# A change to a kernel

A Trainium2 kernel in Tile for eight cores. Each change is traced through the code before it is run; then its result is given, and at the end why.

## The inputs

From the reference program:

~~~python
kernel_name = 'mk_adj_preln_d1_adj_r2_3937d6'
_drawn_inputs = setup_float32
def setup_float32(seed: int=0):
    np.random.seed(seed)
    _w = jnp.asarray
    def _rec_inputs():
        import jax
        import jax.numpy as jnp
        _gk = jax.random.key(0)
        x = 7.22e-05 + 1 * jax.random.normal(jax.random.fold_in(_gk, 1), (8, 2048, 128), jnp.float32)
        _a = jax.random.bernoulli(jax.random.fold_in(_gk, 2), 0.000976562, (2048, 2048))
        _a = jnp.logical_or(_a, jnp.swapaxes(_a, -1, -2))
        _a = jnp.logical_or(_a, jnp.eye(2048, dtype=bool))
        _af = _a.astype(jnp.float32)
        _af = _af * jax.random.uniform(jax.random.fold_in(_gk, 3), (2048, 2048), jnp.float32, 0.05, 0.119748)
        adj = _af
        return (x, adj)
    x, adj = _rec_inputs()
    def _L0_gnn_setup():
        import jax, jax.numpy as jnp
        import numpy as np
        B, N, F_IN, F_OUT = (8, 2048, 128, 128)
        key = jax.random.key(0)
        k1, k2, k3 = jax.random.split(key, 3)
        H = jax.random.normal(k1, (B, N, F_IN), dtype=jnp.float32)
        W = jax.random.normal(k2, (F_IN, F_OUT), dtype=jnp.float32) * (1.0 / np.sqrt(F_IN))
        A = jax.random.normal(k3, (N, N), dtype=jnp.float32) * (1.414 * np.sqrt(2.0 / (N + N)))
        return {'H': H, 'W': W, 'A': A}
    _L0_gnn_all = _L0_gnn_setup()
    _L0_gnn_in = {k: v for k, v in _L0_gnn_all.items() if k in ('W',)}
    del _L0_gnn_all
    return {'x': x, 'adj': adj, 'L0_gnn_W': _L0_gnn_in['W']}
def setup_float32(seed=0):
    import zlib
    import numpy as np
    out = dict(_drawn_inputs(seed))
    spreads = {}
    factors = {}
    for name, (base, spread) in spreads.items():
        noise = np.random.default_rng([zlib.crc32(name.encode()), seed]).standard_normal(out[name].shape)
        drawn = base * np.exp(spread * noise) if base else spread * noise
        out[name] = jnp.asarray(drawn.astype(out[name].dtype))
    for name, factor in factors.items():
        out[name] = (out[name] * factor).astype(out[name].dtype)
    return out
def setup_inputs():
    return {k: jnp.asarray(v).astype(jnp.bfloat16) for k, v in setup_float32(0).items()}
~~~

## The kernel

This version passes the check below.

~~~python
from concourse import bass, mybir
from concourse.libnrt import ArmIdentity, get_dma_mask_from_physical
from concourse.masks import make_identity
F32 = mybir.dt.float32
BF = mybir.dt.bfloat16
ALU = mybir.AluOpType
ACT = mybir.ActivationFunctionType
AX = mybir.AxisListType
ET = mybir.EngineType
B, N, F = 8, 2048, 128
NR = 8
NB = N // NR
T = 16
EPS = 1e-5
N_ARMS = 512
WARM1 = 20
WARM2 = 12
TINY = 2e-35
def input_shard_spec():
    return {"x": (None, ("core_a", "core_b", "hbm"), None)}
def _chip_of(arm):
    base = arm.logical - arm.logical % 8
    chip = {}
    for k in range(N_ARMS):
        a = ArmIdentity(k, n=N_ARMS)
        if base <= a.logical < base + 8 and a.node_id_4 == arm.node_id_4:
            chip[a.logical - base] = a.pa
    assert len(chip) == 8 and all(p.rid == arm.pa.rid for p in chip.values())
    return chip
def _plan():
    plan = {}
    for k in range(N_ARMS):
        arm = ArmIdentity(k, n=N_ARMS)
        chip = _chip_of(arm)
        masks = {r: get_dma_mask_from_physical(chip[r].phys, chip[0].phys) for r in range(1, NR)}
        plan[arm.logical, arm.node_id_4] = (arm.logical % 8, chip[0], masks)
    return plan
PLAN = _plan()
def kernel(tc, ins, outs):
    nc = tc.nc
    x, adj, W = ins["x"], ins["adj"], ins["L0_gnn_W"]
    out = outs[0]
    from contextlib import ExitStack
    with ExitStack() as st:
        pool = st.enter_context(tc.sbuf_pool(name="sb", bufs=1))
        psa = st.enter_context(tc.psum_pool(name="psa", bufs=6))
        psb = st.enter_context(tc.psum_pool(name="psb", bufs=2))
        tmpp = st.enter_context(tc.sbuf_pool(name="tmpp", bufs=3))
        def bank():
            return psa.tile([128, 512], F32, name="bank")
        def side():
            return psb.tile([128, 512], F32, name="side")
        H = [pool.tile([128, T, F], BF, name=f"H{b}") for b in range(B)]
        G = [pool.tile([128, NR, 2 * F], BF, name=f"G{b}") for b in range(B - 1)]
        O = [pool.tile([128, 2 * F], BF, name=f"O{b}") for b in range(B - 1)]
        G7 = [tc.dram_tile([NR, 128, F], BF, name=f"G7{h}") for h in range(2)]
        O7 = [pool.tile([128, F], BF, name=f"O7{h}") for h in range(2)]
        PA = pool.tile([128, NR, T], F32, name="PA")
        tcc = st.enter_context(
            tc.collective(
                replica_groups=[list(range(8))],
                shared_outs=[h[:] for h in H] + [g[:] for g in G] + [g[:, :, :] for g in G7] + [PA[:]],
                sems=20,
            )
        )
        sem_d, sem_lh, sem_lo = tcc.sems[17:20]
        xs = pool.tile([128, B, 2, F], BF, name="xs")
        xf = xs[:].rearrange("p b j f -> p b (j f)")
        xv = x[:, :, :].rearrange("b (p j) f -> p b (j f)", j=2)
        for k in range(2):
            nc.scalar.dma_start(out=xf[:, 2 * k : 2 * k + 2, :], in_=xv[:, 2 * k : 2 * k + 2, :])
        w = pool.tile([F, F], BF, name="w")
        nc.scalar.dma_start(out=w[:], in_=W[:, :])
        p_sp = nc.sync.partition_id()
        p_dve = nc.vector.partition_id()
        acol = pool.tile([128, T, NB], BF, name="acol")
        arow = [pool.tile([128, N], BF, name=f"arow{i}") for i in range(2)]
        acol_src = adj[:, bass.ds(p_sp * NB, NB)].rearrange("(p t) n -> p t n", t=T)
        for i in range(2):
            nc.sync.dma_start(out=arow[i][:], in_=adj[bass.ds(p_sp * NB + 128 * i, 128), :])
        CUTS = tuple(range(0, T + 2, 2))
        for lo, hi in zip(CUTS, CUTS[1:]):
            nc.sync.dma_start(out=acol[:, lo:hi, :], in_=acol_src[:, lo:hi, :])
        nc.sync.dma_start(out=xf[:, 4:8, :], in_=xv[:, 4:8, :])
        st.enter_context(tc.manual_schedule(engines={ET.DVE, ET.PE, ET.Activation, ET.Pool}))
        ident = pool.tile([128, 128], BF, name="ident")
        make_identity(nc, ident[:])
        junk = pool.tile([128, 256], BF, name="junk")
        nc.vector.memset(junk[:], 0.0)
        def warm(n, ps):
            for _ in range(n):
                nc.tensor.matmul(ps[:, 0:NB], junk[:, 0:128], junk[:], start=True, stop=True)
        epst = pool.tile([128, 1], F32, name="epst")
        nc.vector.memset(epst[:], EPS)
        tiny = pool.tile([128, 1], F32, name="tiny")
        nc.vector.memset(tiny[:], TINY)
        dummy = pool.tile([128, 1], F32, name="dummy")
        nc.scalar.activation(out=dummy[:], in_=epst[:], func=ACT.Sqrt)
        sel = pool.tile([128, NB], BF, name="sel")
        nc.vector.tensor_copy(
            out=sel[:].rearrange("k (q t) -> k q t", t=T),
            in_=ident[:, bass.ds(p_dve * 16, 16)].unsqueeze(2).to_broadcast([128, 16, T]),
        )
        neg = pool.tile([128, 8], F32, name="neg")
        nc.vector.tensor_reduce(
            out=neg[:], in_=ident[:].rearrange("p (q e) -> p e q", e=8), axis=AX.X, op=ALU.add, negate=True
        )
        neg7 = pool.tile([128, T], F32, name="neg7")
        nc.vector.tensor_reduce(
            out=neg7[:], in_=ident[:].rearrange("p (q t) -> p t q", t=T), axis=AX.X, op=ALU.add, negate=True
        )
        x7 = pool.tile([128, 2, F], BF, name="x7")
        hw7 = pool.tile([128, 2, F], BF, name="hw7")
        warm(WARM1, side())
        stt = pool.tile([128, 2 * B, 6], F32, name="stats")
        small = {n: pool.tile([128, 2 * B], F32, name=n) for n in ("mean", "df", "v4", "rs")}
        c = pool.tile([128, B, 2, F], BF, name="c")
        cT = pool.tile([128, B, NB], BF, name="cT")
        hw = pool.tile([128, B, 2, F], BF, name="hw")
        def stats(b, j):
            nc.vector.bn_stats(out=stt[:, 2 * b + j, :], in_=xs[:, b, j, :])
        def moments(b, stage):
            mean, df, v4, _ = [small[n][:, 2 * b : 2 * b + 4] for n in ("mean", "df", "v4", "rs")]
            q = stt[:, 2 * b : 2 * b + 4, :]
            if stage == 0:
                nc.vector.tensor_tensor(out=df, in0=q[:, :, 1], in1=q[:, :, 4], op=ALU.subtract)
                nc.vector.tensor_tensor(out=v4, in0=q[:, :, 2], in1=q[:, :, 5], op=ALU.add)
                nc.vector.tensor_tensor(out=mean, in0=q[:, :, 1], in1=q[:, :, 4], op=ALU.add)
            elif stage == 1:
                nc.vector.tensor_tensor(out=df, in0=df, in1=df, op=ALU.mult)
                nc.vector.tensor_scalar(out=mean, in0=mean, scalar1=-0.5, scalar2=None, op0=ALU.mult)
            else:
                nc.vector.scalar_tensor_tensor(out=v4, in0=v4, scalar=4.0 / F, in1=df, op0=ALU.mult, op1=ALU.add)
        def deviation(b):
            v4 = small["v4"][:, 2 * b : 2 * b + 4]
            nc.scalar.activation(out=v4, in_=v4, func=ACT.Sqrt, bias=epst[:], scale=0.25)
        def inverse(b):
            nc.vector.reciprocal(out=small["rs"][:, 2 * b : 2 * b + 4], in_=small["v4"][:, 2 * b : 2 * b + 4])
        def normalize(b, j, eng):
            k = 2 * b + j
            eng.tensor_scalar(
                out=c[:, b, j, :], in0=xs[:, b, j, :], scalar1=small["mean"][:, k : k + 1],
                scalar2=small["rs"][:, k : k + 1], op0=ALU.add, op1=ALU.mult,
            )
        def center(b, j):
            k = 2 * b + j
            nc.vector.tensor_scalar(
                out=c[:, b, j, :], in0=xs[:, b, j, :], scalar1=small["mean"][:, k : k + 1], scalar2=0.0,
                op0=ALU.add, op1=ALU.max,
            )
        def flip(b0):
            ps = side()
            for k in range(4):
                nc.tensor.matmul(
                    ps[:, 128 * k : 128 * k + 128], c[:, b0 + k // 2, k % 2, :], ident[:], start=True, stop=True
                )
            return ps
        def rectify(b, ps, k):
            nc.scalar.activation(
                out=cT[:, b, :].rearrange("f (p j) -> f j p", j=2),
                in_=ps[:, NB * k : NB * k + NB].rearrange("f (j p) -> f j p", j=2), func=ACT.Relu,
            )
        def own(b, j):
            return cT[:, b, :].rearrange("f (p j) -> f j p", j=2)[:, j, :]
        def times_w(b, ps, k):
            for j in range(2):
                o = NB * k + 128 * j
                nc.tensor.matmul(ps[:, o : o + 128], own(b, j), w[:], start=True, stop=True)
        def scale_hw(b0, ps):
            for k in range(4):
                b, j = b0 + k // 2, k % 2
                rs = small["rs"][:, 2 * b + j : 2 * b + j + 1]
                src = ps[k // 2][:, 128 * j : 128 * j + 128]
                if k < 2:
                    nc.scalar.activation(out=hw[:, b, j, :], in_=src, func=ACT.Copy, scale=rs)
                else:
                    nc.vector.tensor_scalar(out=hw[:, b, j, :], in0=src, scalar1=rs, scalar2=None, op0=ALU.mult)
        def keep_hw(b, ps, k):
            nc.scalar.copy(out=hw[:, b, :, :], in_=ps[:, NB * k : NB * k + NB].rearrange("p (j f) -> p j f", j=2))
        def send_h(b):
            inc = tcc.remote_dma_broadcast_einops(
                H[b][:], hw[:, b, :, :], remote_sem=tcc.sems[b], local_sem=sem_lh,
                repeat="R (q e) j f -> S (R q) (e j) f", sizes={"e": 8, "j": 2},
            )
            tcc.wait_inc(tcc.sems[b], inc, acquire=[H[b][:]])
        S = pool.tile([128, T, NB], BF, name="S")
        P = pool.tile([128, T], F32, name="P")
        PAIRS = [(0, 2), (2, 4), (4, 6), (6, 8), (8, 10), (10, 12), (12, 13), (13, 14), (14, 15), (15, 16)]
        banks = {}
        def rows(i, g):
            lo, hi = PAIRS[g]
            if i == 0:
                banks[g] = side() if g in (6, 7) else bank()
            art = arow[i][:].rearrange("p (m t) -> p m t", t=T)
            for t in range(lo, hi):
                o = NB * (t - lo) + 128 * i
                nc.tensor.matmul(
                    banks[g][:, o : o + 128], art[:, :, t], ident[:], start=(i == 0 and t == lo), stop=False
                )
        def cols(g, act):
            lo, hi = PAIRS[g]
            ps = banks[g]
            nc.tensor.matmul(ps[:, 0 : NB * (hi - lo)], ident[:], acol[:, lo:hi, :], start=False, stop=True)
            for t in range(lo, hi):
                src = ps[:, NB * (t - lo) : NB * (t - lo) + NB]
                if act:
                    nc.scalar.activation(out=S[:, t, :], in_=src, func=ACT.Relu, accum_out=P[:, t : t + 1])
                else:
                    nc.vector.tensor_scalar(
                        out=S[:, t, :], in0=src, scalar1=0.0, scalar2=0.0, op0=ALU.max, op1=ALU.add,
                        accum_out=P[:, t : t + 1],
                    )
        for b, j in ((0, 0), (0, 1), (1, 0), (1, 1)):
            stats(b, j)
        moments(0, 0)
        stats(2, 0)
        moments(0, 1)
        moments(0, 2)
        deviation(0)
        for b in (0, 1):
            for j in range(2):
                center(b, j)
        inverse(0)
        stats(2, 1)
        stats(3, 0)
        stats(3, 1)
        f0 = flip(0)
        rectify(0, f0, 0)
        rectify(1, f0, 1)
        for g in range(4):
            rows(0, g)
        g01 = [side(), side()]
        for b in range(2):
            times_w(b, g01[b], 0)
        for k in range(3):
            moments(2, k)
        scale_hw(0, g01)
        deviation(2)
        inverse(2)
        for b in (2, 3):
            for j in range(2):
                normalize(b, j, nc.gpsimd)
        send_h(0)
        for g in range(4, 6):
            rows(0, g)
        for g in range(3):
            rows(1, g)
        cols(0, False)
        rows(1, 3)
        cols(1, True)
        for g in range(4, 6):
            rows(1, g)
        cols(2, False)
        for i in range(2):
            rows(i, 6)
        cols(3, True)
        for i in range(2):
            rows(i, 7)
        cols(4, False)
        cols(5, True)
        for i in range(2):
            rows(i, 8)
        cols(6, False)
        cols(7, False)
        for i in range(2):
            rows(i, 9)
        cols(8, True)
        cols(9, False)
        f2 = flip(2)
        rectify(2, f2, 0)
        rectify(3, f2, 1)
        g2 = side()
        spare = bank()
        warm(3, spare)
        times_w(2, g2, 0)
        warm(1, spare)
        times_w(3, g2, 1)
        keep_hw(2, g2, 0)
        keep_hw(3, g2, 1)
        pinc = tcc.remote_dma_broadcast_einops(
            PA[:], P[:], remote_sem=sem_d, local_sem=sem_lh, repeat="R p t -> S p R t",
        )
        tcc.wait_inc(sem_d, pinc, acquire=[PA[:]])
        send_h(1)
        send_h(2)
        send_h(3)
        for b, j in ((4, 0), (4, 1), (5, 0), (5, 1)):
            stats(b, j)
        moments(4, 0)
        warm(WARM2, spare)
        dsum = pool.tile([128, T], F32, name="dsum")
        dl = pool.tile([128, T], F32, name="dl")
        nc.vector.tensor_reduce(out=dsum[:], in_=PA[:].rearrange("p r t -> p t r"), axis=AX.X, op=ALU.add)
        nc.scalar.activation(out=dsum[:], in_=dsum[:], func=ACT.Sqrt, bias=tiny[:])
        moments(4, 1)
        moments(4, 2)
        stats(6, 0)
        for lo, hi in ((0, 3), (3, T)):
            nc.vector.reciprocal(out=dl[:, lo:hi], in_=dsum[:, lo:hi])
        deviation(4)
        y = {}
        def product(b, j, t):
            if t == 0:
                y[b, j] = bank()
            nc.tensor.matmul(
                y[b, j][:, 0:F], L[t][:].rearrange("k (p j) -> k j p", j=2)[:, j, :], H[b][:, t, :],
                start=(t == 0), stop=(t == T - 1),
            )
        nd = pool.tile([128, 2], F32, name="nd")
        nd7 = pool.tile([128, 2], F32, name="nd7")
        dd = pool.tile([128, 2, T], BF, name="dd")
        def split_degrees():
            nc.vector.tensor_copy(out=dd[:, 0, :], in_=dl[:])
            nc.vector.tensor_tensor(out=dd[:, 1, :], in0=dl[:], in1=dd[:, 0, :], op=ALU.subtract)
        def own_degrees():
            ps = bank()
            rhs = dd[:].rearrange("k a t -> k (a t)")
            nc.tensor.matmul(
                ps[:, 0 : 2 * T], sel[:].rearrange("k (p j) -> k j p", j=2)[:, 0, :], rhs, start=True, stop=True
            )
            for h in range(2):
                o = 2 * T * (h + 1)
                nc.tensor.matmul(
                    ps[:, o : o + 2 * T], sel[:, 128 * h : 128 * h + 128], rhs, start=True, stop=True
                )
            pick = pool.tile([128, 2, 2, 8], F32, name="pick")
            pick7 = pool.tile([128, 2, 2, T], F32, name="pick7")
            for a in range(2):
                nc.vector.tensor_tensor(
                    out=pick[:, :, a, :], in0=ps[:, T * a : T * a + T].rearrange("p (e j) -> p j e", j=2),
                    in1=neg[:].unsqueeze(1).to_broadcast([128, 2, 8]), op=ALU.mult,
                )
            nc.vector.tensor_reduce(out=nd[:], in_=pick[:].rearrange("p j a e -> p j (a e)"), axis=AX.X, op=ALU.add)
            nc.vector.tensor_tensor(
                out=pick7[:].rearrange("p h a t -> p (h a) t"),
                in0=ps[:, 2 * T : 6 * T].rearrange("p (h t) -> p h t", t=T),
                in1=neg7[:].unsqueeze(1).to_broadcast([128, 4, T]), op=ALU.mult,
            )
            nc.vector.tensor_reduce(out=nd7[:], in_=pick7[:].rearrange("p h a t -> p h (a t)"), axis=AX.X, op=ALU.add)
        def last_hw():
            ps = side()
            for h in range(2):
                nc.tensor.matmul(
                    ps[:, F * h : F * h + F], cT[:, B - 1, 128 * h : 128 * h + 128], w[:], start=True, stop=True
                )
            nc.scalar.copy(out=hw7[:], in_=ps[:, 0 : 2 * F].rearrange("p (h f) -> p h f", h=2))
        outv = out[:, :, :].rearrange("b (r p j) f -> b p r (j f)", r=NR, j=2)
        tmps = {}
        def post(b, j):
            if b not in tmps:
                tmps[b] = tmpp.tile([128, 2, F], F32, name="tmp")
            nc.vector.scalar_tensor_tensor(
                out=tmps[b][:, j, :], in0=y[b, j][:, 0:F], scalar=nd[:, j : j + 1], in1=hw[:, b, j, :],
                op0=ALU.mult, op1=ALU.add,
            )
        def close(b, js):
            lo, hi = js
            nc.vector.scalar_tensor_tensor(
                out=O[b][:, F * lo : F * hi], in0=tmps[b][:, lo:hi, :].rearrange("p j f -> p (j f)"), scalar=0.0,
                in1=xf[:, b, F * lo : F * hi], op0=ALU.max, op1=ALU.add,
            )
        def keep(b):
            nc.scalar.dma_start(out=outv[b, :, 0, :], in_=O[b][:])
        def gather(b):
            sem = tcc.sems[B + b]
            for arm in tc.SwitchCoreId([ET.Pool, ET.SP], n=N_ARMS):
                rank, root, masks = PLAN[arm.logical, arm.node_id_4]
                if rank == 0:
                    tcc.wait_inc(sem, sum(m.bit_count() for m in masks.values()), acquire=[G[b][:]])
                    nc.sync.dma_start(out=outv[b, :, 1:, :], in_=G[b][:, 1:, :])
                else:
                    tcc.remote_dma(
                        G[b][:, rank, :], O[b][:], remote_sem=sem, local_sem=sem_lo,
                        pid=root.pnc, routing_id=root.rid, dma_engine_mask=masks[rank],
                    )
        out7 = out[B - 1].rearrange("(r h m) f -> r h m f", r=NR, h=2)
        outg = out[B - 1].rearrange("(r h m) f -> h r (m f)", r=NR, h=2)
        def half(h):
            yh = bank()
            for t in range(T):
                nc.tensor.matmul(
                    yh[:, 0:F], L[t][:, 128 * h : 128 * h + 128],
                    H[B - 1][:, t, :], start=(t == 0), stop=(t == T - 1),
                )
            return yh
        def finish_half(h, yh):
            tmp = tmpp.tile([128, F], F32, name="tmp7")
            nc.vector.scalar_tensor_tensor(
                out=tmp[:], in0=yh[:, 0:F], scalar=nd7[:, h : h + 1], in1=hw7[:, h, :], op0=ALU.mult, op1=ALU.add,
            )
            nc.vector.scalar_tensor_tensor(
                out=O7[h][:], in0=tmp[:], scalar=0.0, in1=x7[:, h, :], op0=ALU.max, op1=ALU.add,
            )
        def keep_half(h):
            nc.scalar.dma_start(out=out7[0, h], in_=O7[h][:])
        def gather_half(h):
            sem = tcc.sems[2 * B - 1 + h]
            for arm in tc.SwitchCoreId([ET.Pool, ET.SP], n=N_ARMS):
                rank, root, masks = PLAN[arm.logical, arm.node_id_4]
                if rank == 0:
                    tcc.wait_inc(sem, sum(m.bit_count() for m in masks.values()), acquire=[G7[h][:, :, :]])
                    nc.sync.dma_start(out=outg[h, 1:, :], in_=G7[h][1:, :, :].rearrange("r m f -> r (m f)"))
                else:
                    tcc.remote_dma(
                        G7[h][rank, :, :], O7[h][:], remote_sem=sem, local_sem=sem_lo,
                        pid=root.pnc, routing_id=root.rid, dma_engine_mask=masks[rank],
                    )
                    if h == 1:
                        tcc.wait_inc(
                            sem_lo, (B + 1) * masks[rank].bit_count(),
                            acquire_for_writing=[o[:] for o in O + O7], block_collective=True,
                        )
        def finish(b):
            post(b, 0)
            post(b, 1)
            close(b, (0, 2))
        def batch(b):
            for t in range(T):
                for j in range(2):
                    product(b, j, t)
        L = [pool.tile([128, NB], BF, name=f"L{t}") for t in range(T)]
        for t in range(T):
            if t in (3, 6, 9, 12, 15):
                nc.scalar.activation(out=L[t][:], in_=S[:, t, :], func=ACT.Copy, scale=dl[:, t : t + 1])
            else:
                nc.vector.tensor_scalar(
                    out=L[t][:], in0=S[:, t, :], scalar1=dl[:, t : t + 1], scalar2=None, op0=ALU.mult
                )
            for j in range(2):
                product(0, j, t)
            if t == 0:
                inverse(4)
                for b in (4, 5):
                    for j in range(2):
                        normalize(b, j, nc.gpsimd)
            if t == 14:
                f4 = flip(4)
        g4 = side()
        for b in (4, 5):
            rectify(b, f4, b - 4)
        nc.scalar.dma_start(out=x7[:], in_=x[B - 1].rearrange("(h m) f -> m h f", h=2))
        split_degrees()
        stats(6, 1)
        stats(7, 0)
        stats(7, 1)
        for k in range(3):
            moments(6, k)
        for t in range(T):
            if t == 1:
                times_w(4, g4, 0)
                keep_hw(4, g4, 0)
                send_h(4)
            if t == 3:
                times_w(5, g4, 1)
                keep_hw(5, g4, 1)
                deviation(6)
                send_h(5)
            if t == 4:
                own_degrees()
                inverse(6)
                for j in range(2):
                    normalize(6, j, nc.vector)
                    normalize(7, j, nc.gpsimd)
            if t == 14:
                f6 = flip(6)
                g6 = side()
                for b in (6, 7):
                    rectify(b, f6, b - 6)
            for j in range(2):
                product(1, j, t)
        finish(0)
        gather(0)
        for t in range(T):
            if t == 4:
                for b in (6, 7):
                    times_w(b, g6, b - 6)
                    keep_hw(b, g6, b - 6)
                last_hw()
            for j in range(2):
                product(2, j, t)
        finish(1)
        keep(0)
        keep(1)
        gather(1)
        send_h(6)
        send_h(7)
        batch(3)
        finish(2)
        keep(2)
        gather(2)
        for b in range(4, B - 1):
            batch(b)
            finish(b - 1)
            keep(b - 1)
            gather(b - 1)
        y7 = half(0)
        finish(B - 2)
        keep(B - 2)
        gather(B - 2)
        finish_half(0, y7)
        keep_half(0)
        gather_half(0)
        y7 = half(1)
        finish_half(1, y7)
        keep_half(1)
        tcc.wait_inc(
            sem_lh, 9 * nc.gpsimd.remote_dma_broadcast_local_sem_inc,
            acquire_for_writing=[hw[:], P[:]], block_collective=True,
        )
        gather_half(1)
~~~

## The check

Each version is built for the chip and then run in the instruction-level simulator with its race detector on. The run must end, and the outputs must be finite and agree with the reference within bounds. A version can fail by a data race, a semaphore race, a deadlock, NaN or inf, wrong values, a read of memory that it has not written, or a refusal by the build. The simulator fills memory that was never written with NaN and refuses most reads of bytes that still belong to an earlier tile. Tile gives a tile its slot at its first write; tiles of one tag take their slots in the order in which the code first writes them, while other ready work may be reordered; a deadlock over slots is found when the kernel is built.

## Change 1, to the kernel above

~~~diff
--- before.py
+++ after.py
@@ -236,16 +236,16 @@
             moments(2, k)
         scale_hw(0, g01)
         deviation(2)
+        for g in range(4, 6):
+            rows(0, g)
+        for g in range(3):
+            rows(1, g)
+        cols(0, False)
         inverse(2)
         for b in (2, 3):
             for j in range(2):
                 normalize(b, j, nc.gpsimd)
         send_h(0)
-        for g in range(4, 6):
-            rows(0, g)
-        for g in range(3):
-            rows(1, g)
-        cols(0, False)
         rows(1, 3)
         cols(1, True)
         for g in range(4, 6):
@@ -445,33 +445,33 @@
         stats(7, 1)
         for k in range(3):
             moments(6, k)
+        deviation(6)
         for t in range(T):
-            if t == 1:
-                times_w(4, g4, 0)
-                keep_hw(4, g4, 0)
-                send_h(4)
-            if t == 3:
-                times_w(5, g4, 1)
-                keep_hw(5, g4, 1)
-                deviation(6)
-                send_h(5)
-            if t == 4:
+            if t == 2:
                 own_degrees()
                 inverse(6)
                 for j in range(2):
                     normalize(6, j, nc.vector)
                     normalize(7, j, nc.gpsimd)
-            if t == 14:
-                f6 = flip(6)
-                g6 = side()
-                for b in (6, 7):
-                    rectify(b, f6, b - 6)
+            if t == 4:
+                times_w(4, g4, 0)
+                keep_hw(4, g4, 0)
+                send_h(4)
+            if t == 5:
+                times_w(5, g4, 1)
+                keep_hw(5, g4, 1)
+                send_h(5)
             for j in range(2):
                 product(1, j, t)
         finish(0)
         gather(0)
         for t in range(T):
-            if t == 4:
+            if t == 0:
+                f6 = flip(6)
+                g6 = side()
+                for b in (6, 7):
+                    rectify(b, f6, b - 6)
+            if t == 7:
                 for b in (6, 7):
                     times_w(b, g6, b - 6)
                     keep_hw(b, g6, b - 6)
~~~

### Trace

1. The diff, in order.
   - Hunk 1: `inverse(2)`, the four Pool `normalize` calls and `send_h(0)` move below `rows(0,4..5)`, `rows(1,0..2)` and `cols(0, False)`. This touches, among others, `small`, `c`, `hw`, `H[0]`, banks 0-2, 4 and 5, `S`, `P`, `sems[0]` and `sem_lh`.
   - Hunk 2a: `deviation(6)` moves ahead of the batch 1 loop.
   - Hunk 2b: `own_degrees`, `inverse(6)` and normalize 6/7 move from t=4 to t=2 (one `bank`, `nd`, `nd7`).
   - Hunk 2c: `times_w`/`keep_hw`/`send_h` of 4 and 5 move from t=1, 3 to t=4, 5 (`g4`, `sems[4..5]`).
   - Hunk 2d: `flip(6)`, `g6` and rectify 6/7 move from t=14 of batch 1 to t=0 of batch 2 (tag `side`).
   - Hunk 2e: W products of 6/7 and `last_hw` move from t=4 to t=7 of batch 2.

2. Hunk 1, engine order. DVE, PE, Activation and Pool are under `tc.manual_schedule`, so the written order is taken as each queue's order. DVE now runs its `scale_hw` part, `cols(0)`, then `inverse(2)`. Does `cols(0)` wait on anything behind `inverse(2)`? It needs `rows(0,0)`, `rows(1,0)` and the `acol` DMA from SP. None reads `rs` or `c`. Pool normalize waits for `inverse(2)`, and `send_h(0)` waits for `hw` from `scale_hw`, written earlier. There is no cycle.

3. Hunk 1, data. `moments(2, k)` covers columns 4..7, `deviation(2)` rewrites `v4` there, and `inverse(2)` reads it afterwards. The first reader of `c[2]` is `flip(2)`, still far below. `rows(0,4..5)` takes the fifth and sixth `bank` tiles: all six slots, the same first-write order. `rows(0,8)`, the seventh, follows `cols(0)`, which frees slot 0.

4. Hunk 2a. `deviation(6)` reads `v4` columns 12..15. `for k in range(3): moments(6, k)` stands just above it, with no second writer before `inverse(6)`. Activation waits there for DVE. Could DVE be waiting on a later Activation instruction? The DVE work ahead is `split_degrees`, stats and moments, whose inputs are `dl`, `xs` and `stt`. It closes.

5. Hunk 2b, bank slots. First writes number banks 0-5, then 8, 9, spare, y00, y01, y10, y11, own: indices 0..13. At t=2 both y1 tiles have been written at t=0, so own is still index 13. Even with both y0 tiles and both y1 tiles live, own makes five of six. Next come y20, taking the sixth, and y21, which takes own's bank, released by the picks on DVE at t=2, ahead of `finish(0)`. Do these picks depend on PE work after y21? Their operands are own, `neg` and `neg7`; own is written by PE at t=2. They do not.

6. Hunk 2b, queues. The picks on DVE wait for PE at t=2, after `product(1,·,0..1)`, which needs `L` and `H[1]`. `H[1]` was sent by every core in `send_h(1)`, before any of this. `inverse(6)` follows `deviation(6)`; Pool normalize 7 now precedes `send_h(4)`, and it waits only on DVE.

7. Hunk 2c. `g4` is first written at t=4 by `times_w(4, g4, 0)`. Its `start=True` matmuls are single and non-accumulating, so the bits cleared by `times_w(5)` harm no partial sum; batch 4's columns 0..255 keep their data. PE writes while Activation reads that bank would collide, by the Trainium skill's PSUM page; both use one tile, whose same-bank accesses Tile serializes. `H[4]` is first read by `batch(4)`.

8. Hunk 2d/2e, side slots. First-write order is f4, g4 (t=4), f6 (batch 2, t=0), g6 (t=7), last. f6 needs f4's release, by rectify 4/5; g6 needs g4's, by `keep_hw(5)`; last needs f6's, by rectify 7. Each release precedes on its queue. Is `cT[7]` ready for `last_hw`? `rectify(7)` is at t=0, `last_hw` at t=7. `hw7` is first read in `finish_half(0)`.

9. Collective order. Pool still sends 0, P, 1..5, gather 0, gather 1, 6, 7. `sem_lh` still collects eight H sends plus P, matching `9 * ...local_sem_inc`. Even if Pool blocks at `wait_inc(sems[4])`, each peer's `send_h(4)` depends only on earlier messages. `send_h(6)` follows `keep_hw(6)`.

10. Weighing. No hunk adds a writer, a tile or an increment. The riskiest access is f6 taking a `side` slot while g4 is in use; it is closed by `rectify(b, f4, b - 4)` before the loop and `keep_hw(5, g4, 1)` before g6. The forecast is a pass.

Verdict before the run: it passes the check (chance of passing: 91 in 100).

### Result

The version passed the check.

## Why change 1 passed

A near version read memory that it had not written, or went out of bounds:

~~~text
concourse.bass_interp.WorkerFailure: Worker process crashed during simulation: 1 (exit code 1), 3 (exit code 1), 4 (exit code 1), 5 (exit code 1), 6 (exit code 1), 7 (exit code 1), 8 (exit code 1)
Worker 1 raised RuntimeError: Attempt to read data for sbuf tensor v4_208 (id: 49) accessed memory that's uninitialized
(The other workers' errors are in this exception's `raised`, and on stderr.)
~~~

From that version to this one:

~~~diff
--- before.py
+++ after.py
@@ -436,5 +436,4 @@
             if t == 14:
                 f4 = flip(4)
-        deviation(6)
         g4 = side()
         for b in (4, 5):
@@ -447,4 +446,5 @@
         for k in range(3):
             moments(6, k)
+        deviation(6)
         for t in range(T):
             if t == 2:
~~~

The easiest place to break was the early `deviation(6)`. It runs `nc.scalar.activation(out=v4, in_=v4, func=ACT.Sqrt, ...)` in place on `v4` columns 12..15. The only earlier writers of those columns are `moments(6, 0)`, with `in0=q[:, :, 2]`, and `moments(6, 2)`, with `scalar=4.0 / F`. In this version `for k in range(3): moments(6, k)` stands directly above `deviation(6)`, and `inverse(6)` at t=2 stands below it.

The near version called it before `g4 = side()`, ahead of those moments and of `stats(6, 1)`, `stats(7, 0)` and `stats(7, 1)`. A read written before its writer gets no edge to that writer, so it met unwritten bytes. The message names `v4_208`, not the columns; 12..15 are likely, since the two hunks move only this call.

The deciding rule is program order in the code, together with the check's refusal of reads of unwritten memory. In the kernel before the change, the call at t == 3 was protected by the same moments standing ahead of the loop.

The delayed `g6` is safe too: its `side` slot follows `g4`, whose last reader is `keep_hw(5, g4, 1)` at t=5. No chip run was made.

The trace in hindsight. Step 4 decided it: it named columns 12..15 and quoted `for k in range(3): moments(6, k)` above the call, the very line the near version lacked there. The recounts agree: own is `bank` index 13, nine sends meet `9 * nc.gpsimd.remote_dma_broadcast_local_sem_inc`, and the `side` order is f4, g4, f6, g6, last.

Step 9's blocking case is only hypothetical: a default `wait_inc` executes nothing and holds no engine, so Pool does not stop at `sems[4]`. Step 10 ranked the f6 slot as riskiest, while the nearest failure lay at step 4's line. The pass settles the slot doubts for the simulator.

To carry over. When an in-place call such as `deviation(6)` is hoisted, find the last instruction that writes the same columns and check that it still stands above the call; an order edge forms only to writers already written.
